# A change to a kernel

A Trainium2 kernel in raw Bass. Each change is traced through the code before it is run; then its result is given, and at the end why.

## The inputs

From the reference program:

~~~python
kernel_name = 'mk_gnn_preln_d4_gnn_r32_f25be0'
~~~

The reference program's inputs, by name, type and shape:

~~~text
x: float32 [50000, 64]
src: int32 [50000]
dst: int32 [50000]
edge_attr_64: float32 [50000, 64]
L0_gnn_W_self0: float32 [64, 64]
L0_gnn_W_neigh0: float32 [64, 64]
L0_gnn_b0: float32 [64]
L0_gnn_W_self1: float32 [64, 64]
L0_gnn_W_neigh1: float32 [64, 64]
L0_gnn_b1: float32 [64]
L1_gnn_l1_wq: float32 [64, 128]
L1_gnn_l1_bq: float32 [128]
L1_gnn_l1_wk: float32 [64, 128]
L1_gnn_l1_bk: float32 [128]
L1_gnn_l1_wv: float32 [64, 128]
L1_gnn_l1_bv: float32 [128]
L1_gnn_l1_ws: float32 [64, 64]
L1_gnn_l1_bs: float32 [64]
L1_gnn_l2_wq: float32 [64, 128]
L1_gnn_l2_bq: float32 [128]
L1_gnn_l2_wk: float32 [64, 128]
L1_gnn_l2_bk: float32 [128]
L1_gnn_l2_wv: float32 [64, 128]
L1_gnn_l2_bv: float32 [128]
L1_gnn_l2_ws: float32 [64, 64]
L1_gnn_l2_bs: float32 [64]
L2_gnn_W1: float32 [128, 64]
L2_gnn_b1: float32 [128]
L2_gnn_W2: float32 [128, 128]
L2_gnn_b2: float32 [128]
L2_gnn_W3: float32 [64, 128]
L2_gnn_b3: float32 [64]
L3_gnn_W_m1: float32 [192, 64]
L3_gnn_b_m1: float32 [64]
L3_gnn_W_m2: float32 [64, 64]
L3_gnn_b_m2: float32 [64]
L3_gnn_W_u1: float32 [64, 64]
L3_gnn_b_u1: float32 [64]
L3_gnn_W_u2: float32 [64, 64]
L3_gnn_b_u2: float32 [64]
L3_gnn_ln_gamma: float32 [64]
L3_gnn_ln_beta: float32 [64]
~~~

## The kernel

This version passes the check below. Parts that the changes do not touch are left out, as marked.

~~~python
import concourse.bass as bass
from concourse import mybir
from contextlib import ExitStack
N = 50000
E = 50000
D = 64
DH = 128
NT = 100
W = 128
T = N // NT
G = 5
GROUPS = T // G
HI, LO = 20, 25
HB = 8
CH = 125
EPAD = 391 * W + W
PADDST = 1 << 20
BIG = 1.0e30
FLOOR = -1.0e29
F32 = mybir.dt.float32
BF16 = mybir.dt.bfloat16
I32 = mybir.dt.int32
ALU = mybir.AluOpType
ACT = mybir.ActivationFunctionType
AX = mybir.AxisListType.X
LN = "red cen sq var ln rstd nrm "
CONV = ("oh he tr_h ht tr_o oht mm_g gt exp_g prod dot tr_a fwd seg sub exp tr_p wm agg den rec state_in state tr ct mm ")
PASS_STAGES = {
# ... lines 29 to 39 left out
NAMES = sorted({n for v in PASS_STAGES.values() for n in v.split()})
LOADS = {0: "x", 1: "idx hs", 2: "idx hs x", 3: "idx hs flag", 4: "idx hs flag x", 5: "idx hs", 6: "idx hs",
         7: "idx hs x", 8: "idx hs ea hr x"}
STORES = {0: "a", 1: "a", 2: "a b", 3: "a", 4: "a b", 5: "a", 6: "a", 7: "a b c", 8: "b"}
EDGE_PASSES = range(1, 9)
SKEWED = (3, 4, 8)
def rank(table, p, name):
    return sum(name in table[q].split() for q in range(p))
def start(p, name):
    return 2 + (GROUPS + 2 * (name == "oh")) * rank(PASS_STAGES, p, name)
def done(p, name, g, par):
    return g + (start(p, name) + par + 1)
def before(p, name, g, par):
    return g + (start(p, name) + par - 1)
def ended(table, p, name, per):
    return per * (GROUPS // 2) * rank(table, p + 1, name)
def loaded(p, name, g):
    return 8 * g + (8 * GROUPS * rank(LOADS, p, name) + 16)
def gathered_at(p, g):
    return 8 * G * g + (8 * G * GROUPS * (p - 1) + 32 * G)
def gathered_before(p, g):
    return 8 * G * g + (8 * G * GROUPS * (p - 1) + 16 * G)
def stored_before(p, name, g):
    return 8 * g + (8 * GROUPS * rank(STORES, p, name) + 16)
def build(nc, a, out):
    ctx = ExitStack()
    with ctx:
        ctx.enter_context(nc.allow_non_contiguous_dma(reason="short index columns and biases"))
        def sb(name, shape, dt=F32):
            return ctx.enter_context(nc.sbuf_tensor(name, shape, dt))
        def sem(name):
            return ctx.enter_context(nc.semaphore(name))
        def dram(name, shape, dt=F32):
            return nc.dram_tensor(name, shape, dt, kind="Internal").ap()
# ... lines 74 to 84 left out
        def tiles_of(table):
            return table.rearrange("(t p) f -> p t f", p=NT)
# ... lines 87 to 92 left out
        ident = sb("ident", [128, 128])
# ... lines 94 to 130 left out
        m65 = sb("m65", [128, 2, G, 65])
# ... lines 132 to 140 left out
        w0, w1, w2, w3 = (sb(f"w{k}", [NT, 2, G, D]) for k in range(4))
# ... lines 142 to 146 left out
        pr = sb("pr", [128, 2, G, 2, 65])
        al = sb("al", [128, 2, 2 * G])
        rowm = sb("rowm", [2 * G, 2, 4, W])
        flags = sb("flags", [2 * G, 2, 2, W])
# ... lines 151 to 189 left out
        P = ctx.enter_context(nc.psum_tensor("psum_all", [128, 8 * 512], F32))
        def pb(k, cols=512, off=0):
            return P[:, k * 512 + off:k * 512 + off + cols]
        def tiles(x, f):
            return x.rearrange("p (u f) -> p u f", f=f)
        IN_BANKS = ((0, 3), (3, G))
        def of_bank(k, part, rows):
            u0, u1 = IN_BANKS[part]
            return pb(k + part, (u1 - u0) * 130)[0:rows, :].rearrange("p (u h f) -> p u h f", h=2, f=65)
        def of_tile(k, u):
            return pb(k + u // 3, 130, (u % 3) * 130)
        S = {n: sem(f"st_{n}") for n in NAMES}
        L = {n: [sem(f"loaded_{n}{par}") for par in range(2)] for n in ("idx", "hs", "hr", "x", "flag", "ea")}
        ST = {n: [sem(f"stored_{n}{par}") for par in range(2)] for n in "abc"}
        gathered = [sem(f"gathered{par}") for par in range(2)]
# ... lines 205 to 229 left out
        SELF = {1: Ht[0], 2: Ht[1], 3: Ht[2], 4: Ht[3], 5: Ht[4], 6: Ht[5], 7: Ht[6], 8: Ht[7]}
        TABLE = dict(SELF)
        TABLE[8] = Ht[8]
        XIN = {0: a["x"], 2: a["x"], 4: X1, 7: X2, 8: X3}
        OUTA = {p: Ht[p] for p in range(8)}
        OUTB = {2: X1, 4: X2, 7: X3, 8: out}
        OUTC = {7: Ht[8]}
        def pass_written(eng, p):
            for n in STORES[p].split():
                for par in range(2):
                    eng.wait_ge(ST[n][par], 16 + ended(STORES, p, n, 16))
        def hold(eng):
            eng.sem_inc(held, 1)
        XSTEPS = {1: (1, 11), 2: (0, 8), 3: (7, 39), 4: (7, 39), 5: (0, 8), 6: (0, 8), 7: (0, 8), 8: (0, 18)}
        def further(eng, p, xb, xmaxc, body, prepare=None):
            first, each = XSTEPS[p]
            hold(eng)
            with eng.If(xmaxc > W):
                if prepare is not None:
                    prepare()
                    hold(eng)
                if first:
                    eng.reg_add(xb, xb, first)
                with eng.Fori(W, xmaxc, W) as j:
                    body(j)
                    hold(eng)
                    eng.reg_add(xb, xb, each)
        def skewed(eng, half, tails):
            def job(par, i):
                return par, i, i * 2
            half(job(0, 0), None, None)
            half(job(1, 0), job(0, 0), None)
            with eng.Fori(0, GROUPS // 2 - 1) as i:
                half(job(0, i + 1), job(1, i), job(0, i) if tails else None)
                half(job(1, i + 1), job(0, i + 1), job(1, i) if tails else None)
            last = GROUPS // 2 - 1
            half(None, job(1, last), job(0, last) if tails else None)
            if tails:
                half(None, None, job(1, last))
        def at(eng, xb, k):
            return eng.snap(xb, min_val=1, max_val=1 << 30) + k
# ... lines 271 to 373 left out
                def late(par, g):
                    tile0 = bass.ds(g * G + par * G, G)
                    if "hr" in names:
                        sp.wait_ge(S["pre"], before(p, "pre", g, par))
                        sp.dma_start(tiles(hsb[:, par, 0:G * D], D), tiles_of(SELF[p])[:, tile0, :]).then_inc(L["hr"][par], 16)
                    if "x" in names:
                        reader = "cen" if p == 0 else "xadd"
                        sp.wait_ge(S[reader], before(p, reader, g, par))
                        sp.dma_start(xres[:, par, :, :], tiles_of(XIN[p])[:, tile0, :]).then_inc(L["x"][par], 16)
# ... lines 383 to 436 left out
            def const(ins):
                nonlocal k
                k += 1
                ins.then_inc(pool_c, 1)
                pool.wait_ge(pool_c, k)
# ... lines 442 to 490 left out
                def gather(par, g):
                    pool.wait_ge(L["idx"][par], loaded(p, "idx", g))
                    pool.wait_ge(S[reader], before(p, reader, g, par))
                    hold(pool)
                    for u in range(G):
                        pool.indirect_dma_start(rows[:, par, u, 0:width], None, table,
                                                bass.IndirectOffsetOnAxis(ap=nidx[:, par, u:u + 1], axis=0))\
                            .then_inc(gathered[par], 16)
                def windows(par, i):
                    xmaxc = pool.value_load(maxc[0:1, bass.ds(i, 1)], min_val=0, max_val=E)
                    def body(j):
                        pool.wait_ge(baton[p], at(pool, xb, 1))
                        hold(pool)
                        for u in range(G):
                            pool.indirect_dma_start(xrows[:, u, 0:width], None, table,
                                                    bass.IndirectOffsetOnAxis(ap=xsrc[:, u:u + 1], axis=0))\
                                .then_inc(x_g, 16)
                        pool.reg_add(xg, xg, 16 * G)
                        pool.wait_ge(x_g, pool.snap(xg, min_val=1, max_val=1 << 30))
                        pool.sem_inc(baton[p], 1)
# ... lines 511 to 527 left out
        def _(pe):
# ... lines 529 to 571 left out
            def turn_onehots(q, onehot):
                for u in range(G):
                    ins = turn(pb(q + 2 + u // 4, W, (u % 4) * W)[0:NT, :], onehot[:, u, :], ident[:, :])
                return ins
            def node_to_edge(q, par):
                for u in range(G):
                    ins = mm(of_tile(q + 2, u), ohT[:, par, u * W:(u + 1) * W],
                             gS[:, par, u * 130:(u + 1) * 130], start=True, stop=True)
                return ins
            def weighted_sums(q, par, onehot):
                for u in range(G):
                    ins = mm(of_tile(q + 2, u)[0:NT, :], onehot[:, u, :], pr[:, par, u, :, :].rearrange("p h f -> p (h f)"),
                             start=True, stop=True)
                return ins
            def turn_rows(q, par, flag_rows):
                turn(pb(q, 2 * G), rowm[:, par, 1, :], ident[0:2 * G, 0:2 * G])
                return turn(pb(q, 2 * G, 16), flag_rows, ident[0:2 * G, 0:2 * G])
            def pick(q, onehot):
                for k in range(2):
                    for h in range(2):
                        for u in range(G):
                            c = h * G + u
                            ins = mm(pb(q, 1, 32 + 16 * k + c)[0:NT, :], onehot[:, u, :], xcol[:, 1 - k, c:c + 1],
                                     start=True, stop=True)
                return ins
            def turn_features(q, e):
                for u in range(G):
                    ins = turn(pb(q + 2 + u // 4, W, (u % 4) * W)[0:D, :], e[:, u, :], ident[:, :])
                return ins
            def messages(q, par, rows):
                mm(pb(q + 1, G * D), ident[:, :], rows[:, :, 0:D], start=True, stop=False)
                for u in range(G):
                    o = pb(q + 1, D, u * D)
                    mm(o, ohT[:, par, u * W:(u + 1) * W], ysb[:, par, u * D:(u + 1) * D], start=False, stop=False)
                    ins = mm(o, eT[:, par, u * W:(u + 1) * W], m1w[0:D, 2, :], start=False, stop=u == G - 1)
                return ins
            def message_sums(q, par, onehot):
                for u in range(G):
                    ins = mm(pb(q, 65, u * 65)[0:NT, :], onehot[:, u, :], sg[:, par, u, :], start=True, stop=True)
                return ins
            def conv_half(p, front, back, tail):
                l = p - 3
                end = "out" if p == 3 else "xadd"
                def need(name, job):
                    pe.wait_ge(S[name], done(p, name, job[2], job[0]))
                def freed(name, job):
                    pe.wait_ge(S[name], before(p, name, job[2], job[0]))
                f = 4 * front[0] if front else None
                if front:
                    par = front[0]
                    need("he", front)
                    pe.wait_ge(L["hs"][par], loaded(p, "hs", front[2]))
                    freed("ct", front)
                    freed(end, front)
                    hold(pe)
                    for u in range(G):
                        ins = turn(pb(f, NT, u * NT)[0:66, :], hs66[:, par, u, :], ident[0:NT, 0:NT])
                    ins.then_inc(S["tr_h"], 1)
                if back:
                    par = back[0]
                    need("dot", back)
                    turn(pb(4 * par, W)[0:2 * G, :], al[:, par, :], ident[:, :]).then_inc(S["tr_a"], 1)
                if front:
                    par = front[0]
                    need("oh", front)
                    freed("den", front)
                    freed("state_in", front)
                    turn_onehots(f, oh[:, par, :, :]).then_inc(S["tr_o"], 1)
                    need("ht", front)
                    for u in range(G):
                        ins = mm(of_tile(f, u)[0:NT, :], hT[:, par, u * NT:(u + 1) * NT],
                                 qk[:, l, :, :].rearrange("p h f -> p (h f)"), start=True, stop=True)
                    ins.then_inc(S["mm_g"], 1)
                if back:
                    par = back[0]
                    need("exp", back)
                    hold(pe)
                    turn(pb(4 * par + 1, 2 * G), rowm[:, par, 3, :], ident[0:2 * G, 0:2 * G]).then_inc(S["tr_p"], 1)
                if front:
                    need("gt", front)
                    need("oht", front)
                    node_to_edge(f, front[0]).then_inc(S["exp_g"], 1)
                if back:
                    par, i, g = back
                    q = 4 * par
                    xmaxc = pe.value_load(maxc[0:1, bass.ds(i, 1)], min_val=0, max_val=E)
                    need("wm", back)
                    weighted_sums(q, par, oh[:, par, :, :]).then_inc(S["agg"], 1)
                    if True:
                        def prepare():
                            pe.wait_ge(baton[p], at(pe, xb, 1))
                            hold(pe)
                            turn_rows(q, par, flags[:, par, 1, :]).then_inc(baton[p], 1)
                            pe.wait_ge(baton[p], at(pe, xb, 4))
                            hold(pe)
                            pick(q, oh[:, par, :, :]).then_inc(baton[p], 1)
                        def body(j):
# ... lines 669 to 672 left out
                            hold(pe)
                            node_to_edge(q, par).then_inc(baton[p], 1)
                            pe.wait_ge(baton[p], at(pe, xb, 13))
                            hold(pe)
                            turn(pb(q, W)[0:2 * G, :], al[:, par, :], ident[:, :]).then_inc(baton[p], 1)
                            pe.wait_ge(baton[p], at(pe, xb, 18))
                            hold(pe)
                            turn(pb(q + 1, 2 * G), rowm[:, par, 3, :], ident[0:2 * G, 0:2 * G])\
                                .then_inc(baton[p], 1)
                            pe.wait_ge(baton[p], at(pe, xb, 20))
                            hold(pe)
                            weighted_sums(q, par, xoh).then_inc(baton[p], 1)
                            hold(pe)
                            turn_rows(q, par, xflag[:, 1, :]).then_inc(baton[p], 1)
                            pe.wait_ge(baton[p], at(pe, xb, 24))
                            hold(pe)
                            pick(q, xoh).then_inc(baton[p], 1)
                        further(pe, p, xb, xmaxc, body, prepare)
                    need("state", back)
                    for u in range(G):
                        ins = turn(pb(q, NT, u * NT), c128[:, par, u, :], ident[0:NT, 0:NT])
                    ins.then_inc(S["tr"], 1)
                    need("ct", back)
                    for u in range(G):
                        cols = slice(u * NT, (u + 1) * NT)
                        o = pb(q + 1, D, u * D)[0:NT, :]
                        mm(o, ctb[:, par, cols], vw[:, l, :], start=True, stop=False)
                        ins = mm(o, hT[:, par, cols], sw[:, l, :], start=False, stop=True)
                    ins.then_inc(S["mm"], 1)
            def message_half(p, front, back, tail):
                def need(name, job):
                    pe.wait_ge(S[name], done(p, name, job[2], job[0]))
                def freed(name, job):
                    pe.wait_ge(S[name], before(p, name, job[2], job[0]))
                if front:
                    par = front[0]
                    f = 4 * par
                    pe.wait_ge(L["hs"][par], loaded(p, "hs", front[2]))
                    freed("pre", front)
                    for u in range(G):
# ... lines 713 to 751 left out
                if front:
                    par = front[0]
                    pe.wait_ge(L["ea"][par], 5 * loaded(p, "ea", front[2]))
                    need("oht", front)
                    hold(pe)
# ... lines 757 to 762 left out
                if front:
                    par = front[0]
                    pe.wait_ge(gathered[par], gathered_at(p, front[2]))
                    need("yt", front)
                    need("et", front)
                    messages(f, par, m65[:, par, :, :]).then_inc(S["mm_z"], 1)
                if back:
                    par = back[0]
# ... lines 771 to 775 left out
            for p in range(1, NPASS):
# ... lines 777 to 782 left out
                with pe.Fori(0, GROUPS // 2) as i:
                    g = i * 2
                    xmaxc = pe.value_load(maxc[0:1, bass.ds(i, 1)], min_val=0, max_val=E)
                    def need(name, par):
                        pe.wait_ge(S[name], done(p, name, g, par))
                    def freed(name, par):
                        pe.wait_ge(S[name], before(p, name, g, par))
# ... lines 790 to 792 left out
                        def sums_of(par, onehot, m, add):
                            q = 4 * par
                            for u in range(G):
                                c = u * width
                                ins = mm(pb(q + c // 512, width, c % 512)[0:NT, :], onehot[:, u, :], m[:, u, 0:width],
                                         start=not add, stop=not add or u == G - 1 or (c + width) % 512 == 0)
                            return ins
# ... lines 800 to 811 left out
                            def body(j):
                                pe.wait_ge(baton[p], at(pe, xb, 5))
                                hold(pe)
                                sums_of(par, xoh, xrows, False).then_inc(baton[p], 1)
# ... lines 816 to 853 left out
                    elif p == 6:
# ... lines 855 to 860 left out
                        for par in range(2):
                            need("ct", par)
                            freed("relu", par)
                            mm(pb(4 * par + 3, G * NT), g2t[:, :], ctb[:, par, :], start=True, stop=True).then_inc(S["mm"], 1)
                        for par in range(2):
                            need("relu", par)
# ... lines 867 to 887 left out
        def _(act):
# ... lines 889 to 891 left out
            for n in "abc":
                for par in range(2):
                    act.dma_start(prime_d[:, :], ident[0:16, 0:16]).then_inc(ST[n][par], 16)
                    act.wait_ge(ST[n][par], 16)
            for n in ACT_STAGES.split():
# ... lines 897 to 900 left out
            def conv_half(p, front, back, tail):
                def need(name, job):
                    act.wait_ge(S[name], done(p, name, job[2], job[0]))
                def store(name, job, buf, producer, table):
                    need(producer, job)
                    act.dma_start(tiles_of(table)[:, bass.ds(job[2] * G + job[0] * G, G), :], buf).then_inc(ST[name][job[0]], 16)
                if front:
                    par = front[0]
                    need("tr_h", front)
                    fn(hT[:, par, :], pb(4 * par, G * NT)[0:66, :], ACT.Copy).then_inc(S["ht"], 1)
                if tail:
                    par = tail[0]
                    need("cen", tail)
                    fn(w1[:, par, :, :], w0[:, par, :, :], ACT.Square).then_inc(S["sq"], 1)
                if front:
                    par = front[0]
                    need("tr_o", front)
                    fn(ohT[:, par, :], P[0:NT, (4 * par + 2) * 512:(4 * par + 2) * 512 + G * W], ACT.Copy).then_inc(S["oht"], 1)
                if back:
                    par = back[0]
                    need("sub", back)
                    fn(rowm[:, par, 3, :], rowm[:, par, 2, :], ACT.Exp).then_inc(S["exp"], 1)
                if front:
                    par = front[0]
                    need("mm_g", front)
                    fn(gS[:, par, 0:390], pb(4 * par, 390)[0:NT, :], ACT.Copy)
                    fn(gS[:, par, 390:650], pb(4 * par + 1, 260)[0:NT, :], ACT.Copy).then_inc(S["gt"], 1)
                if tail:
                    par = tail[0]
                    need("var", tail)
                    fn(small[:, par, 2, 0:G], small[:, par, 1, 0:G], ACT.Ln, bias=epsc[0:NT, 0:1], scale=1.0 / D)\
                        .then_inc(S["ln"], 1)
                    need("ln", tail)
                    fn(small[:, par, 3, 0:G], small[:, par, 2, 0:G], ACT.Exp, scale=-0.5).then_inc(S["rstd"], 1)
                if back:
                    par, i, g = back
                    xmaxc = act.value_load(maxc[0:1, bass.ds(i, 1)], min_val=0, max_val=E)
                    if True:
                        def body(j):
                            act.wait_ge(baton[p], at(act, xb, 9))
                            fn(ohT[:, par, :], P[0:NT, (4 * par + 2) * 512:(4 * par + 2) * 512 + G * W], ACT.Copy)\
                                .then_inc(baton[p], 1)
                            act.wait_ge(baton[p], at(act, xb, 17))
                            fn(rowm[:, par, 3, :], rowm[:, par, 2, :], ACT.Exp).then_inc(baton[p], 1)
                            act.wait_ge(baton[p], at(act, xb, 31))
                            fn(xs[:, 3:5, :], xs[:, 3:5, :], ACT.Exp).then_inc(baton[p], 1)
                        further(act, p, xb, xmaxc, body)
                    need("tr", back)
                    fn(ctb[:, par, :], pb(4 * par, G * NT), ACT.Copy).then_inc(S["ct"], 1)
                if tail:
                    store("a", tail, w3[:, tail[0], :, :], "nrm", OUTA[p])
                if back and p == 3:
                    need("mm", back)
                    act.wait_ge(ST["a"][par], stored_before(p, "a", g))
                    fn(w3[:, par, :, :], tiles(pb(4 * par + 1, G * D)[0:NT, :], D), ACT.Copy).then_inc(S["out"], 1)
                    store("a", back, w3[:, par, :, :], "out", OUTA[p])
                if back and p == 4:
                    store("b", back, w2[:, par, :, :], "xadd", OUTB[p])
            def message_half(p, front, back, tail):
                def need(name, job):
                    act.wait_ge(S[name], done(p, name, job[2], job[0]))
                if front:
                    par = front[0]
                    need("tr_h", front)
                    fn(hT[0:65, par, :], pb(4 * par, G * NT)[0:65, :], ACT.Copy).then_inc(S["ht"], 1)
                if tail:
                    par = tail[0]
                    need("cen", tail)
                    fn(w1[:, par, :, :], w0[:, par, :, :], ACT.Square).then_inc(S["sq"], 1)
                if back:
                    par, i, g = back
                    xmaxc = act.value_load(maxc[0:1, bass.ds(i, 1)], min_val=0, max_val=E)
                    if True:
                        def body(j):
# ... lines 975 to 982 left out
                            act.wait_ge(baton[p], at(act, xb, 11))
                            fn(z1[:, par, :], z1[:, par, :], ACT.Exp, scale=-1.0).then_inc(baton[p], 1)
                            act.wait_ge(baton[p], at(act, xb, 12))
                            fn(z2[:, par, :], z1[:, par, :], ACT.Ln, bias=epsc[:, 1:2]).then_inc(baton[p], 1)
                            act.wait_ge(baton[p], at(act, xb, 14))
                            fn(z1[:, par, :], z2[:, par, :], ACT.Exp).then_inc(baton[p], 1)
                        further(act, p, xb, xmaxc, body)
                if front:
                    par = front[0]
                    need("tr_o", front)
                    fn(ohT[:, par, :], P[0:NT, (4 * par + 2) * 512:(4 * par + 2) * 512 + G * W], ACT.Copy).then_inc(S["oht"], 1)
                if back:
                    par = back[0]
# ... lines 996 to 1001 left out
                if tail:
# ... lines 1003 to 1006 left out
                    need("ln", tail)
                    fn(small[:, par, 3, 0:G], small[:, par, 2, 0:G], ACT.Exp, scale=-0.5).then_inc(S["rstd"], 1)
                if front:
                    par = front[0]
                    need("tr_e", front)
                    fn(eT[:, par, :], P[0:D, (4 * par + 2) * 512:(4 * par + 2) * 512 + G * W], ACT.Copy).then_inc(S["et"], 1)
                if back:
# ... lines 1014 to 1016 left out
                    need("uabs", back)
                    fn(ue[:, par, :], ue[:, par, :], ACT.Exp, scale=-1.0).then_inc(S["u1"], 1)
                    need("u1", back)
                    fn(ue[:, par, :], ue[:, par, :], ACT.Ln, bias=epsc[0:D, 1:2]).then_inc(S["u2"], 1)
# ... lines 1021 to 1024 left out
                if back:
                    par = back[0]
                    need("ulsig", back)
                    fn(ue[:, par, :], ue[:, par, :], ACT.Exp).then_inc(S["u3"], 1)
                if front:
                    par = front[0]
                    need("abs", front)
                    fn(z1[:, par, :], z1[:, par, :], ACT.Exp, scale=-1.0).then_inc(S["e1"], 1)
                    need("e1", front)
                    fn(z2[:, par, :], z1[:, par, :], ACT.Ln, bias=epsc[:, 1:2]).then_inc(S["e2"], 1)
# ... lines 1035 to 1057 left out
                    def need(name, par):
                        act.wait_ge(S[name], done(p, name, g, par))
                    def freed(name, par):
                        act.wait_ge(S[name], before(p, name, g, par))
                    def store(name, par, buf, producer, table):
                        need(producer, par)
                        act.dma_start(tiles_of(table)[:, bass.ds(g * G + par * G, G), :], buf).then_inc(ST[name][par], 16)
# ... lines 1065 to 1118 left out
        def _(dve):
            v = nc.vector
            k = 0
            def step(ins):
                nonlocal k
                k += 1
                ins.then_inc(s_dve, 1)
                dve.wait_ge(s_dve, k)
            def split(x, q, r, by):
                step(v.tensor_scalar(q[:, :], x[:, :], 1.0 / by, None, ALU.mult))
                step(v.tensor_copy(dwork[:, :], q[:, :]))
                step(v.tensor_copy(q[:, :], dwork[:, :]))
                step(v.scalar_tensor_tensor(r[:, :], q[:, :], -float(by), x[:, :], ALU.mult, ALU.add))
                step(v.tensor_scalar(c1[:, :], r[:, :], 0.0, None, ALU.is_lt))
                step(v.tensor_tensor(q[:, :], q[:, :], c1[:, :], ALU.subtract))
                step(v.scalar_tensor_tensor(r[:, :], c1[:, :], float(by), r[:, :], ALU.mult, ALU.add))
                step(v.tensor_scalar(c1[:, :], r[:, :], float(by), None, ALU.is_ge))
                step(v.tensor_tensor(q[:, :], q[:, :], c1[:, :], ALU.add))
                step(v.scalar_tensor_tensor(r[:, :], c1[:, :], -float(by), r[:, :], ALU.mult, ALU.add))
# ... lines 1138 to 1158 left out
            dve.wait_ge(s_load, 16 * N_WEIGHT_LOADS)
            v.tensor_tensor(swrow[0:1, :, :], bvrow[0:1, :, 0, :], bvrow[0:1, :, 1, :], ALU.add).then_inc(s_sw, 1)
            dve.wait_ge(s_sw, 1)
            v.tensor_scalar(swrow[0:1, :, :], swrow[0:1, :, :], 0.5, None, ALU.mult).then_inc(w_dve, 1)
# ... lines 1163 to 1200 left out
            def by_node(table, tile0, f):
                return table[:, tile0].unsqueeze(2).broadcast_to([NT, G, f])
            def bias5(n):
                return bias_b[n][:, :].unsqueeze(1).broadcast_to([NT, G, D])
            def small5(par, row, f):
                return small[:, par, row, 0:G].unsqueeze(2).broadcast_to([NT, G, f])
            def heads(x, rows, f):
                return x.rearrange("p (h u) -> p u h", h=2).unsqueeze(3).broadcast_to([rows, G, 2, f])
            def both(x):
                return x.unsqueeze(2).broadcast_to([128, G, 2, 65])
            def onehots(into, rel):
                return v.tensor_tensor(into, iota_f[:, 0:NT].unsqueeze(1).broadcast_to([128, G, NT]),
                                       rel.unsqueeze(2).broadcast_to([128, G, NT]), ALU.is_equal)
            xb = dve.alloc_register("xb_dve")
            def job_helpers(p, job):
                par, i, g = job
                def baton_at(n):
                    dve.wait_ge(baton[p], at(dve, xb, n))
                def xonehots(par, n):
                    v.tensor_copy(xdf[:, :], xdst[:, :]).then_inc(baton[p], 1)
                    baton_at(n + 1)
                    v.tensor_tensor(xdf[:, :], xdf[:, :], base_f[:, bass.ds(g * G + par * G, G)], ALU.subtract)\
                        .then_inc(baton[p], 1)
                    baton_at(n + 2)
                    onehots(xoh[:, :, :], xdf[:, :]).then_inc(baton[p], 1)
                return baton_at, xonehots
            def conv_half(p, front, back, tail):
                def need(name, job):
                    dve.wait_ge(S[name], done(p, name, job[2], job[0]))
                def freed(name, job):
                    dve.wait_ge(S[name], before(p, name, job[2], job[0]))
                if front:
                    par, i, g = front
                    freed("tr_h", front)
                    v.tensor_copy(hs66[:, par, :, D + 1], hasedge[:, bass.ds(g * G + par * G, G)]).then_inc(S["he"], 1)
                if back:
                    par, i, g = back
                    q = 4 * par
                    need("tr_a", back)
                    dve.wait_ge(L["flag"][par], 2 * loaded(p, "flag", g))
                    v.tensor_tensor_scan(rowm[:, par, 0, :], flags[:, par, 0, :], pb(q, W)[0:2 * G, :], -BIG,
                                         ALU.add, ALU.max).then_inc(S["fwd"], 1)
                    need("fwd", back)
                    v.tensor_tensor_scan(rowm[:, par, 1, W - 1::-1], flags[:, par, 1, W - 1::-1],
                                         rowm[:, par, 0, W - 1::-1], -BIG, ALU.add, ALU.max).then_inc(S["seg"], 1)
                    need("seg", back)
                    v.tensor_tensor(rowm[:, par, 2, :], pb(q, W)[0:2 * G, :], rowm[:, par, 1, :],
                                    ALU.subtract).then_inc(S["sub"], 1)
                if tail:
                    par = tail[0]
                    need("xadd", tail)
                    v.reduce_sum(small[:, par, 0, 0:G], w2[:, par, :, :], AX).then_inc(S["red"], 1)
                    need("red", tail)
                    v.scalar_tensor_tensor(w0[:, par, :, :], small5(par, 0, D), -1.0 / D, w2[:, par, :, :],
                                           ALU.mult, ALU.add).then_inc(S["cen"], 1)
                if back:
                    par = back[0]
                    need("tr_p", back)
                    v.tensor_tensor(pr[:, par, :, :, :], both(m65[:, par, :, :]),
                                    heads(pb(q + 1, 2 * G), 128, 65), ALU.mult).then_inc(S["wm"], 1)
                if tail:
                    par = tail[0]
                    need("sq", tail)
                    v.reduce_sum(small[:, par, 1, 0:G], w1[:, par, :, :], AX).then_inc(S["var"], 1)
                if front:
                    par = front[0]
                    need("exp_g", front)
                    dve.wait_ge(gathered[par], gathered_at(p, front[2]))
                    for part, (u0, u1) in enumerate(IN_BANKS):
                        ins = v.tensor_tensor(pr[:, par, u0:u1, :, :], of_bank(4 * par + 2, part, 128),
                                              both(m65[:, par, :, :])[:, u0:u1], ALU.mult)
                    ins.then_inc(S["prod"], 1)
                if back:
                    par, i, g = back
                    xmaxc = dve.value_load(maxc[0:1, bass.ds(i, 1)], min_val=0, max_val=E)
                    sums = [of_bank(q + 2, part, NT) for part in range(2)]
                    den = small[:, par, 5, :]
                    den2 = den.rearrange("p (h u) -> p u h", h=2)
                    cview = c128[:, par, :, :].rearrange("p u (h f) -> p u h f", h=2)
                    baton_at, xonehots = job_helpers(p, back)
                    need("agg", back)
# ... lines 1282 to 1292 left out
                    if True:
# ... lines 1294 to 1296 left out
                        def node_maxima(into, n):
                            v.tensor_scalar(xcol[:, 0, :], pb(q, 2 * G, 16), -1.0, None, ALU.is_lt).then_inc(baton[p], 1)
                            baton_at(n + 1)
                            v.tensor_tensor(xcol[:, 1, :], pb(q, 2 * G), xcol[:, 0, :], ALU.mult).then_inc(baton[p], 1)
                            baton_at(n + 3)
                            v.tensor_scalar(xs[:, 1, :], pb(q, 2 * G, 48)[0:NT, :], -FLOOR, FLOOR, ALU.mult, ALU.add)\
                                .then_inc(baton[p], 1)
                            baton_at(n + 4)
                            v.tensor_tensor(into, xs[:, 1, :], pb(q, 2 * G, 32)[0:NT, :], ALU.add).then_inc(baton[p], 1)
                            baton_at(n + 5)
                        def prepare():
                            for part, (u0, u1) in enumerate(IN_BANKS):
                                ins = v.tensor_copy(state[:, u0:u1], sums[part])
                            ins.then_inc(baton[p], 1)
                            baton_at(2)
                            node_maxima(mx, 2)
                        def body(j):
                            baton_at(2)
                            xonehots(par, 2)
                            baton_at(5)
                            v.tensor_scalar(xrf[:, :], xrow[:, :], -BIG, None, ALU.mult).then_inc(baton[p], 1)
                            baton_at(6)
                            for s in range(2):
                                v.tensor_tensor(xflag[:, s, 1 - s:W - s], xrf[:, 1:W], xrf[:, 0:W - 1],
                                                ALU.subtract).then_inc(baton[p], 1)
                                baton_at(7 + s)
                            baton_at(11)
# ... lines 1324 to 1331 left out
                            v.tensor_tensor_scan(rowm[:, par, 0, :], xflag[:, 0, :], pb(q, W)[0:2 * G, :], -BIG,
                                                 ALU.add, ALU.max).then_inc(baton[p], 1)
                            baton_at(15)
                            v.tensor_tensor_scan(rowm[:, par, 1, W - 1::-1], xflag[:, 1, W - 1::-1],
# ... lines 1336 to 1338 left out
                            v.tensor_tensor(rowm[:, par, 2, :], pb(q, W)[0:2 * G, :], rowm[:, par, 1, :],
                                            ALU.subtract).then_inc(baton[p], 1)
                            baton_at(19)
                            v.tensor_tensor(pr[:, par, :, :, :], both(xm65[:, :, :]), heads(pb(q + 1, 2 * G), 128, 65),
# ... lines 1343 to 1347 left out
                            ins.then_inc(baton[p], 1)
                            v.tensor_tensor(xs[:, 2, :], mx, xs[:, 0, :], ALU.max).then_inc(baton[p], 1)
                            baton_at(29)
                            v.tensor_tensor(xs[:, 3, :], mx, xs[:, 2, :], ALU.subtract).then_inc(baton[p], 1)
                            v.tensor_tensor(xs[:, 4, :], xs[:, 0, :], xs[:, 2, :], ALU.subtract).then_inc(baton[p], 1)
                            baton_at(32)
                            v.tensor_copy(mx, xs[:, 2, :]).then_inc(baton[p], 1)
# ... lines 1355 to 1357 left out
                            baton_at(35)
                            v.tensor_tensor(state, state, xsum, ALU.add).then_inc(baton[p], 1)
                            baton_at(36)
                            v.tensor_scalar(den2, state[:, :, :, D], 1e-16, None, ALU.add).then_inc(baton[p], 1)
                            baton_at(37)
                            v.reciprocal(den, den).then_inc(baton[p], 1)
                            baton_at(38)
                            v.tensor_tensor(cview, state[:, :, :, 0:D], heads(den, NT, D), ALU.mult)\
                                .then_inc(baton[p], 1)
                            baton_at(39)
                        further(dve, p, xb, xmaxc, body, prepare)
                    dve.sem_inc(S["state"], 1)
                if front:
                    par = front[0]
                    need("prod", front)
                    v.reduce_sum(al[:, par, :].rearrange("p (h u) -> p u h", h=2), pr[:, par, :, :, :], AX)\
                        .then_inc(S["dot"], 1)
                if tail:
                    par, i, g = tail
                    need("rstd", tail)
                    v.tensor_tensor(small[:, par, 3, 0:G], small[:, par, 3, 0:G], dinv[:, bass.ds(g * G + par * G, G)],
                                    ALU.mult).then_inc(S["rsc"], 1)
                    need("rsc", tail)
                    dve.wait_ge(ST["a"][par], stored_before(p, "a", g))
                    v.scalar_tensor_tensor(w3[:, par, :, :], w0[:, par, :, :], 0.0, small5(par, 3, D),
                                           ALU.max, ALU.mult).then_inc(S["nrm"], 1)
                if back:
                    par, i, g = back
                    onehots(oh[:, par, :, :], drel[:, bass.ds(g * G + (2 + par) * G, G)]).then_inc(S["oh"], 1)
                    if p == 4:
                        need("mm", back)
                        dve.wait_ge(L["x"][par], loaded(p, "x", g))
                        dve.wait_ge(ST["b"][par], stored_before(p, "b", g))
                        v.tensor_tensor(w2[:, par, :, :], tiles(pb(q + 1, G * D)[0:NT, :], D),
                                        xres[:, par, :, :], ALU.add).then_inc(S["xadd"], 1)
                hold(dve)
            def message_half(p, front, back, tail):
                def need(name, job):
                    dve.wait_ge(S[name], done(p, name, job[2], job[0]))
                def freed(name, job):
                    dve.wait_ge(S[name], before(p, name, job[2], job[0]))
                if tail:
                    par = tail[0]
                    need("pre", tail)
                    v.reduce_sum(small[:, par, 0, 0:G], w2[:, par, :, :], AX).then_inc(S["red"], 1)
                    need("red", tail)
                    v.scalar_tensor_tensor(w0[:, par, :, :], small5(par, 0, D), -1.0 / D, w2[:, par, :, :],
                                           ALU.mult, ALU.add).then_inc(S["cen"], 1)
                if back:
                    par, i, g = back
# ... lines 1408 to 1415 left out
                    if True:
                        def body(j):
# ... lines 1418 to 1420 left out
                            v.scalar_tensor_tensor(z2[:, par, :], pb(q + 1, G * D), 0.0, z2[:, par, :],
                                                   ALU.min, ALU.subtract).then_inc(baton[p], 1)
                            baton_at(15)
                            v.tensor_tensor(sg[:, par, :, 0:D], tiles(pb(q + 1, G * D), D), tiles(z1[:, par, :], D),
# ... lines 1425 to 1436 left out
                if back:
                    par = back[0]
                    need("mm", back)
                    v.tensor_scalar(uz[:, par, :], pb(q + 3, G * NT)[0:D, :], u1b[:, 0:1], None, ALU.add).then_inc(S["ub"], 1)
                if tail:
                    par, i, g = tail
# ... lines 1443 to 1458 left out
                    v.tensor_tensor(w3[:, par, :, :], w0[:, par, :, :], xres[:, par, :, :], ALU.add).then_inc(S["xadd"], 1)
# ... lines 1460 to 1500 left out
                    def need(name, par):
                        dve.wait_ge(S[name], done(p, name, g, par))
                    def freed(name, par):
                        dve.wait_ge(S[name], before(p, name, g, par))
                    def tile0(par):
                        return bass.ds(g * G + par * G, G)
                    def baton_at(n):
                        dve.wait_ge(baton[p], at(dve, xb, n))
                    def xonehots(par, n):
                        v.tensor_copy(xdf[:, :], xdst[:, :]).then_inc(baton[p], 1)
                        baton_at(n + 1)
                        v.tensor_tensor(xdf[:, :], xdf[:, :], base_f[:, tile0(par)], ALU.subtract).then_inc(baton[p], 1)
                        baton_at(n + 2)
                        onehots(xoh[:, :, :], xdf[:, :]).then_inc(baton[p], 1)
                    def next_onehots():
                        for par in range(2):
                            need("agg", par)
                            onehots(oh[:, par, :, :], drel[:, bass.ds(g * G + (2 + par) * G, G)]).then_inc(S["oh"], 1)
# ... lines 1519 to 1522 left out
                            def mean(rows, signal, sem_of):
                                hold(dve)
                                signal(v.tensor_copy(deg[:, tile0(par)], rows[:, :, D]), "deg")
                                signal(v.tensor_scalar(inv, deg[:, tile0(par)], 1.0, None, ALU.max), "max")
                                hold(dve)
                                signal(v.reciprocal(inv, inv), "rec")
                                signal(v.tensor_tensor(c128[:, par, :, 0:D], rows[:, :, 0:D],
                                                       by_node(invdeg, tile0(par), D), ALU.mult), "ev")
                            def main_signal(ins, name):
                                ins.then_inc(S[name], 1)
                                need(name, par)
# ... lines 1534 to 1537 left out
                            def prepare():
                                v.tensor_copy(state, sums).then_inc(baton[p], 1)
                                baton_at(1)
                            def body(j):
                                baton_at(2)
                                xonehots(par, 2)
                                baton_at(6)
                                v.tensor_tensor(state, state, sums, ALU.add).then_inc(baton[p], 1)
                                baton_at(7)
                                steps = [7]
                                def x_signal(ins, name):
                                    steps[0] += 1
                                    ins.then_inc(baton[p], 1)
                                    baton_at(steps[0])
                                mean(state, x_signal, None)
# ... lines 1553 to 1567 left out
                            def body(j):
                                xsum = tiles(xt[:, 0:G * width], width)
                                baton_at(2)
                                xonehots(par, 2)
                                baton_at(6)
                                v.tensor_tensor(xsum, sums, by_node(scale, tile0(par), width), ALU.mult)\
                                    .then_inc(baton[p], 1)
                                baton_at(7)
                                v.tensor_tensor(into, into, xsum, ALU.add).then_inc(baton[p], 1)
                                baton_at(8)
# ... lines 1578 to 1656 left out
NPASS = 9
PE_STAGES = "tr mm mm2 agg tr_h tr_o mm_g exp_g tr_a tr_p mm_y tr_e mm_z"
ACT_STAGES = "ct out relu exp ht oht gt yt et abs uabs e1 e2 e3 u1 u2 u3 sq ln rstd"
DVE_STAGES = ("oh he ev state state_in deg max rec den xadd prod dot fwd seg sub wm pre prob rsc red cen var nrm gam bet "
              "lsig silu ub ulsig usilu")
POOL_CONSTS = 22
CNT_DONE, SCOL_DONE, FLAG_DONE, WSF_DONE = 25, 28, 32, 37
W_DVE = 11
N_WEIGHT_LOADS = 46
def kernel(**inputs):
# ... lines 1667 to 1672 left out
    for name in sorted(inputs):
        x = _np.ascontiguousarray(inputs[name])
        arrays[f"in_{name}_dram"] = x
        args[name] = nc.dram_tensor(f"in_{name}_dram", x.shape, _mybir.dt.from_np(x.dtype), kind="ExternalInput").ap()
    out = nc.dram_tensor("out_0_dram", (N, D), F32, kind="ExternalOutput").ap()
# ... lines 1678 to 1681 left out
~~~

## The check

Each version is built for the chip and then run in the instruction-level simulator with its race detector on. The run must end, and the outputs must be finite and agree with the reference within bounds. A version can fail by a data race, a semaphore race, a deadlock, NaN or inf, wrong values, a read of memory that it has not written, or a refusal by the build. The simulator fills memory that was never written with NaN and refuses most reads of bytes that still belong to an earlier tile. The race detector takes semaphore waits and drains, with what follows from them, as order. Queue order serves between TensorE's matmuls and transposes, except in the row-tile case below; on another engine it does not order a compute instruction's write after an earlier compute instruction's read, whatever the distance. It also counts as data races, when nothing orders them, two engines on one PSUM bank and 32-partition quadrant, reads included; two matmuls from different row tiles of one tiling mode into one bank and quadrant; and two Pool instructions in which different Q7 cores both read or both write the same 16 partitions, the cores being counted from each operand's start partition. A wait on an engine's compute instruction covers its earlier compute instructions. Most reads of SBUF or PSUM bytes last written under another tensor's name are refused, padding included.

## Change 1, to the kernel above

~~~diff
--- before.py
+++ after.py
@@ -627,30 +627,24 @@
                     for u in range(G):
                         ins = turn(pb(f, NT, u * NT)[0:66, :], hs66[:, par, u, :], ident[0:NT, 0:NT])
                     ins.then_inc(S["tr_h"], 1)
-                if back:
-                    par = back[0]
-                    need("dot", back)
-                    turn(pb(4 * par, W)[0:2 * G, :], al[:, par, :], ident[:, :]).then_inc(S["tr_a"], 1)
                 if front:
                     par = front[0]
                     need("oh", front)
                     freed("den", front)
                     freed("state_in", front)
                     turn_onehots(f, oh[:, par, :, :]).then_inc(S["tr_o"], 1)
+                if back:
+                    par = back[0]
+                    need("exp", back)
+                    hold(pe)
+                    turn(pb(4 * par + 1, 2 * G), rowm[:, par, 3, :], ident[0:2 * G, 0:2 * G]).then_inc(S["tr_p"], 1)
+                if front:
+                    par = front[0]
                     need("ht", front)
                     for u in range(G):
                         ins = mm(of_tile(f, u)[0:NT, :], hT[:, par, u * NT:(u + 1) * NT],
                                  qk[:, l, :, :].rearrange("p h f -> p (h f)"), start=True, stop=True)
                     ins.then_inc(S["mm_g"], 1)
-                if back:
-                    par = back[0]
-                    need("exp", back)
-                    hold(pe)
-                    turn(pb(4 * par + 1, 2 * G), rowm[:, par, 3, :], ident[0:2 * G, 0:2 * G]).then_inc(S["tr_p"], 1)
-                if front:
-                    need("gt", front)
-                    need("oht", front)
-                    node_to_edge(f, front[0]).then_inc(S["exp_g"], 1)
                 if back:
                     par, i, g = back
                     q = 4 * par
@@ -688,6 +682,11 @@
                             hold(pe)
                             pick(q, xoh).then_inc(baton[p], 1)
                         further(pe, p, xb, xmaxc, body, prepare)
+                if front:
+                    need("gt", front)
+                    need("oht", front)
+                    node_to_edge(f, front[0]).then_inc(S["exp_g"], 1)
+                if back:
                     need("state", back)
                     for u in range(G):
                         ins = turn(pb(q, NT, u * NT), c128[:, par, u, :], ident[0:NT, 0:NT])
@@ -699,6 +698,9 @@
                         mm(o, ctb[:, par, cols], vw[:, l, :], start=True, stop=False)
                         ins = mm(o, hT[:, par, cols], sw[:, l, :], start=False, stop=True)
                     ins.then_inc(S["mm"], 1)
+                if front:
+                    need("dot", front)
+                    turn(pb(f, W)[0:2 * G, :], al[:, front[0], :], ident[:, :]).then_inc(S["tr_a"], 1)
             def message_half(p, front, back, tail):
                 def need(name, job):
                     pe.wait_ge(S[name], done(p, name, job[2], job[0]))
@@ -916,10 +918,6 @@
                     par = front[0]
                     need("tr_o", front)
                     fn(ohT[:, par, :], P[0:NT, (4 * par + 2) * 512:(4 * par + 2) * 512 + G * W], ACT.Copy).then_inc(S["oht"], 1)
-                if back:
-                    par = back[0]
-                    need("sub", back)
-                    fn(rowm[:, par, 3, :], rowm[:, par, 2, :], ACT.Exp).then_inc(S["exp"], 1)
                 if front:
                     par = front[0]
                     need("mm_g", front)
@@ -947,15 +945,20 @@
                         further(act, p, xb, xmaxc, body)
                     need("tr", back)
                     fn(ctb[:, par, :], pb(4 * par, G * NT), ACT.Copy).then_inc(S["ct"], 1)
+                if front:
+                    par = front[0]
+                    need("sub", front)
+                    fn(rowm[:, par, 3, :], rowm[:, par, 2, :], ACT.Exp).then_inc(S["exp"], 1)
                 if tail:
                     store("a", tail, w3[:, tail[0], :, :], "nrm", OUTA[p])
                 if back and p == 3:
+                    par, i, g = back
                     need("mm", back)
                     act.wait_ge(ST["a"][par], stored_before(p, "a", g))
                     fn(w3[:, par, :, :], tiles(pb(4 * par + 1, G * D)[0:NT, :], D), ACT.Copy).then_inc(S["out"], 1)
                     store("a", back, w3[:, par, :, :], "out", OUTA[p])
                 if back and p == 4:
-                    store("b", back, w2[:, par, :, :], "xadd", OUTB[p])
+                    store("b", back, w2[:, back[0], :, :], "xadd", OUTB[p])
             def message_half(p, front, back, tail):
                 def need(name, job):
                     act.wait_ge(S[name], done(p, name, job[2], job[0]))
@@ -1233,19 +1236,6 @@
                     par, i, g = front
                     freed("tr_h", front)
                     v.tensor_copy(hs66[:, par, :, D + 1], hasedge[:, bass.ds(g * G + par * G, G)]).then_inc(S["he"], 1)
-                if back:
-                    par, i, g = back
-                    q = 4 * par
-                    need("tr_a", back)
-                    dve.wait_ge(L["flag"][par], 2 * loaded(p, "flag", g))
-                    v.tensor_tensor_scan(rowm[:, par, 0, :], flags[:, par, 0, :], pb(q, W)[0:2 * G, :], -BIG,
-                                         ALU.add, ALU.max).then_inc(S["fwd"], 1)
-                    need("fwd", back)
-                    v.tensor_tensor_scan(rowm[:, par, 1, W - 1::-1], flags[:, par, 1, W - 1::-1],
-                                         rowm[:, par, 0, W - 1::-1], -BIG, ALU.add, ALU.max).then_inc(S["seg"], 1)
-                    need("seg", back)
-                    v.tensor_tensor(rowm[:, par, 2, :], pb(q, W)[0:2 * G, :], rowm[:, par, 1, :],
-                                    ALU.subtract).then_inc(S["sub"], 1)
                 if tail:
                     par = tail[0]
                     need("xadd", tail)
@@ -1255,6 +1245,7 @@
                                            ALU.mult, ALU.add).then_inc(S["cen"], 1)
                 if back:
                     par = back[0]
+                    q = 4 * par
                     need("tr_p", back)
                     v.tensor_tensor(pr[:, par, :, :, :], both(m65[:, par, :, :]),
                                     heads(pb(q + 1, 2 * G), 128, 65), ALU.mult).then_inc(S["wm"], 1)
@@ -1262,14 +1253,6 @@
                     par = tail[0]
                     need("sq", tail)
                     v.reduce_sum(small[:, par, 1, 0:G], w1[:, par, :, :], AX).then_inc(S["var"], 1)
-                if front:
-                    par = front[0]
-                    need("exp_g", front)
-                    dve.wait_ge(gathered[par], gathered_at(p, front[2]))
-                    for part, (u0, u1) in enumerate(IN_BANKS):
-                        ins = v.tensor_tensor(pr[:, par, u0:u1, :, :], of_bank(4 * par + 2, part, 128),
-                                              both(m65[:, par, :, :])[:, u0:u1], ALU.mult)
-                    ins.then_inc(S["prod"], 1)
                 if back:
                     par, i, g = back
                     xmaxc = dve.value_load(maxc[0:1, bass.ds(i, 1)], min_val=0, max_val=E)
@@ -1369,9 +1352,30 @@
                     dve.sem_inc(S["state"], 1)
                 if front:
                     par = front[0]
+                    need("exp_g", front)
+                    dve.wait_ge(gathered[par], gathered_at(p, front[2]))
+                    for part, (u0, u1) in enumerate(IN_BANKS):
+                        ins = v.tensor_tensor(pr[:, par, u0:u1, :, :], of_bank(4 * par + 2, part, 128),
+                                              both(m65[:, par, :, :])[:, u0:u1], ALU.mult)
+                    ins.then_inc(S["prod"], 1)
+                if front:
+                    par = front[0]
                     need("prod", front)
                     v.reduce_sum(al[:, par, :].rearrange("p (h u) -> p u h", h=2), pr[:, par, :, :, :], AX)\
                         .then_inc(S["dot"], 1)
+                if front:
+                    par, i, g = front
+                    f = 4 * par
+                    need("tr_a", front)
+                    dve.wait_ge(L["flag"][par], 2 * loaded(p, "flag", g))
+                    v.tensor_tensor_scan(rowm[:, par, 0, :], flags[:, par, 0, :], pb(f, W)[0:2 * G, :], -BIG,
+                                         ALU.add, ALU.max).then_inc(S["fwd"], 1)
+                    need("fwd", front)
+                    v.tensor_tensor_scan(rowm[:, par, 1, W - 1::-1], flags[:, par, 1, W - 1::-1],
+                                         rowm[:, par, 0, W - 1::-1], -BIG, ALU.add, ALU.max).then_inc(S["seg"], 1)
+                    need("seg", front)
+                    v.tensor_tensor(rowm[:, par, 2, :], pb(f, W)[0:2 * G, :], rowm[:, par, 1, :],
+                                    ALU.subtract).then_inc(S["sub"], 1)
                 if tail:
                     par, i, g = tail
                     need("rstd", tail)
~~~

### Trace

**1. The hunks, in order.**
- PE `conv_half`: `tr_a` for `back` is removed. `tr_p` (bank q+1) now precedes `mm_g` (banks f, f+1).
- PE: `node_to_edge(f, ...)` with `exp_g` (banks f+2, f+3; reads `ohT`, `gS`) moves behind `further(...)`, before `tr`.
- PE: `tr_a` for `front` is added at the end: reads `al[:, front[0]]`, writes `pb(f, W)`, waits `dot`.
- ACT: `exp` (`rowm` row 2 to row 3) moves from `back` to `front`, behind `ct`. p 3 rebinds `par, i, g`; p 4 uses `back[0]`.
- DVE: `fwd`, `seg`, `sub` leave `back`. `q = 4 * par` is set in the `wm` block. `prod` moves behind `state`. `fwd`, `seg`, `sub` return for `front` after `dot`, on `pb(f, W)`, `flags`, `rowm`.

**2. Schedule model.** `skewed` gives half n: front = job n, back = n-1, tail = n-2 (where tails are on). Job parity is n mod 2, so front has f = 0 and back q = 4, or the reverse. Tail shares front's parity.
- Half 0: front job 0 only.
- Half 1: front 1, back 0.
- Half 50: front 50 (f = 0), back 49 (q = 4), tail 48.
- GROUPS = 100, so half 100: no front, back 99, tail 98. Half 101, with tails: tail 99.

**3. Semaphore totals.** Does each moved stage still increment once per job in job order? `tr_a`, `fwd`, `seg`, `sub`, `exp` run in halves 0 to 99, once each, where they ran in halves 1 to 100. `done` gives g+par+1+start, hence job 0 waits for start+1 and job 99 for start+100. Each name still has one incrementing engine. The count is unchanged.

**4. Order per engine in half n, for a cycle.**
- PE: tr_h(n), tr_o(n), tr_p(n-1), mm_g(n), agg(n-1), windows(n-1), exp_g(n), tr(n-1), mm(n-1), tr_a(n).
- ACT: ht(n), sq(n-2), oht(n), gt(n), ln and rstd(n-2), windows(n-1), ct(n-1), exp(n), stores, p 3 out.
- DVE: he(n), red/cen(n-2), wm(n-1), var(n-2), agg wait, windows, state(n-1), prod(n), dot(n), fwd/seg/sub(n), rsc/nrm(n-2), oh, p 4 xadd(n-1).

Can tr_p(n-1) block? It needs exp(n-1), which ACT issued in half n-1. DVE wm needs only tr_p. ACT gt needs mm_g, which needs ht, ACT's first item. exp_g needs gt and oht, both before ACT's windows. PE reaches tr, which needs state; DVE reaches state without exp_g(n) or any front stage after it. ct follows tr, mm follows ct. prod needs exp_g, dot needs prod, tr_a(n) needs dot and sits after mm. fwd needs tr_a, and exp needs sub. Every edge goes forward.

**5. Tail and end stages.** cen(n-2) needs xadd(n-2), made at the end of half n-1 on DVE. sq, var, ln and rstd sit before the windows on both engines. nrm follows sub on DVE; the ACT store waiting on it follows exp(n), which needs only sub. p 3 `out` needs mm(n-1), before tr_a. p 4 xadd(n-1) needs mm(n-1). In half 0 there is no back: PE runs tr_h, tr_o, mm_g, exp_g, tr_a, and DVE runs he, prod, dot, fwd, seg, sub. In half 100 `f` is None and every use is under `if front`. No cycle in the printed code.

**6. PSUM, front job.** Bank f: tr_h write, ht read; mm_g writes f and f+1 after `need("ht", front)`; gt reads them. tr_a(n) then writes f. Is gt finished? dot follows prod, prod follows exp_g, exp_g has `need("gt", front)`. Banks f+2, f+3: tr_o write, oht read, exp_g write after `need("oht", front)`, prod read. Back's windows touch q to q+3 only, and tail touches no PSUM. Four banks apart, so no shared bank.

**7. PSUM, across halves.** Half n+1 makes job n the back. DVE last reads its bank f in sub(n). The next write there is windows `turn_rows`, after PE waited exp(n), which ACT issued after sub(n). tr_p(n) writes q+1, last read by gt(n). agg(n) writes q+2, q+3, last read by prod(n), behind `need("wm", back)`. tr_h(n+1) writes job n-1's first bank, behind `freed("ct", front)` and `freed(end, front)`. All of these transposes and matmuls start at partition 0, so no second row tile arises.

**8. SBUF reuse.** `pr[:, par]`: prod(n) overwrites what agg(n-2) and its windows read on PE; the exp_g(n) wait covers earlier PE work. wm(n) overwrites `pr` that dot(n) read on the same engine, where queue order does not serve. PE's `need("dot", front)`, tr_a, sub, exp, tr_p, then `need("tr_p", back)` close it. `al`: dot(n) against PE reads of n-2 is covered by exp_g(n).

**9. `rowm`.** Row 0 and row 1 of parity par were last read by PE in windows(n-2); fwd(n) waits tr_a(n), a later PE instruction. Row 3: exp(n) overwrites what tr_p(n-2) or a window turn read; sub(n) comes after tr_a(n). Row 2: sub(n) overwrites what ACT read in n-2, which PE had awaited before its later turn, then tr_a(n). Windows(n-1) use the other parity. `ohT` and `gS` of front are untouched by back's body, which uses its own `par`.

**10. Removed waits.** Did windows rely on the removed ones? PE `prepare` reads `flags[:, par, 1, :]` and `rowm` row 1 of job n-1. Their DMA wait and scan happened in half n-1, and PE holds `need("exp", back)`. That orders both.

**11. Flag load.** fwd(n) now needs the load one half earlier. The load sits in `early`, partly left out; `late` prints only hr and x. The target `2 * loaded(...)` is unchanged. PE reads flags in windows(n) after seg(n) and agg(n), in the old and new order alike. A release for n+2 must therefore already lie behind those windows, and nothing moved weakens that. Whether SP puts load n behind something of half n's end cannot be seen.

**12. Python names.** Does any closure see a changed `par` or `q`? PE: the inserted front block uses `front[0]` without rebinding `par`, so `tr` and `mm` keep back's `par` and q. ACT: ct uses back's `par` before the front rebind; p 3 rebinds to back, p 4 uses `back[0]`. DVE: `q` is set in the wm block under `back` before its first use; front uses `f`; the last back block rebinds `par, i, g`, and `q` still belongs to back. `node_maxima` and `body` are traced inside `further`, before any rebind.

**13. Operands.** The scans and `prod` are the same instructions with another parity: one PSUM input each, the rest SBUF. The fp32 transpose writes 10 partitions by 128 columns. Legal as before. `hold` on `tr_p` moves with it.

**14. Pass ends.** After half 99 all front stages are complete, so pass 4's first tr_a finds the counts `start` assumes. Pass 3's last PE reads precede pass 4's on PE.

**15. Weighing.** No fault follows from the printed lines. The riskiest new access is tr_a(n) into `pb(f, W)` in the same half that ACT read it; `need("gt", front)` through exp_g, prod and `need("dot", front)` closes it. The residual risk is SP's unseen order of the flag load. The forecast is a pass.

Verdict before the run: it passes the check (chance of passing: 85 in 100).

### Result

The version passed the check.

## Why change 1 passed

A near version failed with a data race:

~~~text
RaceCondition: Single-core race (core 0)
WRITE(w2) without proper synchronization with prior op READ(w2) that updates stored_b0 to 832, but this WRITE only waited on stored_b0 >= 816. The prior op is SDMA packets on HWDGE queue of Activation (qActDynamicHW) engines 0,1,2,3,4,5,6,7,8,9 (#506 on engine 0).
Prior Instruction I-9858 : ACT DMACopy wait:S[st_xadd]>=103 out=[dt.float32@x2_set:[[64, 100], [6400, 5], [1, 64]]] in=[dt.float32@w2_set+320:[[640, 100], [64, 5], [1, 64]]] queue=qActDynamicHW mode=Copy oob_is_err=True cce_op=AluOpType.bypass single_packet=False ant_dge_precooked=True  update:S[stored_b0]+=16
[cut]
~~~

From that version to this one:

~~~diff
--- before.py
+++ after.py
@@ -959,5 +959,5 @@
                     store("a", back, w3[:, par, :, :], "out", OUTA[p])
                 if back and p == 4:
-                    store("b", back, w2[:, par, :, :], "xadd", OUTB[p])
+                    store("b", back, w2[:, back[0], :, :], "xadd", OUTB[p])
             def message_half(p, front, back, tail):
                 def need(name, job):
~~~

The move puts `par = front[0]` in the ACT `conv_half`, after `ct` and before the stores. Front and back are consecutive jobs with opposite parities. A store of the back job that still used `par` would read the front job's half of `w2`. This version prints `store("b", back, w2[:, back[0], :, :], "xadd", OUTB[p])`, and the pass 3 branch rebinds `par, i, g = back`.

The near version kept `w2[:, par, :, :]`. Its message fits the first back job of pass 4: `done` gives 2 + 100 + 0 + 1 = 103 for `xadd`, and the store takes `stored_b0` from 816 to 832. Yet its input is `w2_set+320`, and 320 = 5 × 64 is the start of parity 1. The later write of that half is likely job 1's `xadd`. It waits on `ST["b"][1]`, and the only order known to it on `stored_b0` is 816, from job 0's own wait.

The deciding rule is in the code: a store's buffer half must match the parity of the semaphore that releases it. The message shows the mismatch. Before the change, the last binding of `par` ahead of that store was the back job's.

The moved `tr_a` is safe on its bank because `need("gt", front)`, `exp_g`, `prod` and `need("dot", front)` order it after the ACT reads of that bank.

On a chip. No chip run of this version is shown, and a pass in the simulator leaves that open.

The trace in hindsight. The forecast was right. Step 12 decided it: it saw that "p 4 uses `back[0]`" while front rebinds `par`, which is exactly what the near version lacks.

Step 9 is false in "Row 0 and row 1 of parity par were last read by PE": `turn_rows` reads row 1 only, and row 0 is read by the DVE backward scan. Step 13 is false in "one PSUM input each": the `seg` scan reads `flags` and `rowm`, with no PSUM input. Its "with another parity" is also false for `prod`, which served the front job before the change and still does; only its place moved.

Step 11 rested on the left-out part of `early`. The pass settles its doubt about the flag load for this check: no hang or race came from it.

To carry over. When a block for another pipeline job is moved inside a Python function that rebinds `par`, check every later use of `par`, store buffers included. Where the semaphore that guards its reuse is one per parity, as `ST["b"]` is here, the buffer half must have the same parity as that semaphore.
